# A change to a kernel

A Trainium2 kernel in Tile for eight cores. Each change is traced through the code before it is run; then its result is given, and at the end why.

## The inputs

From the reference program:

~~~python
kernel_name = 'mk_xattn_ffn_d1_seqx_r2_4f4bd9'
~~~

The reference program's inputs, by name, type and shape, before any split over the cores:

~~~text
x: bfloat16 [8, 512, 2048]
ctx_4096: bfloat16 [8, 512, 2048]
L0_ffn_A_w: bfloat16 [512, 2048]
L0_ffn_B_w: bfloat16 [2048, 512]
L0_ffn_Wq_w: bfloat16 [16, 2048]
L0_ffn_keys: bfloat16 [64, 16]
~~~

## The kernel

This version passes the check below.

~~~python
import ml_dtypes
import numpy as np
import concourse.bass as bass
import concourse.tile as tile
from concourse import mybir
from concourse.replica_groups import get_dma_mask_from_physical
from concourse.libnrt import PhysicalAddress, logical_to_physical_core_id
F32 = mybir.dt.float32
I32 = mybir.dt.int32
F16 = mybir.dt.float16
BF16 = mybir.dt.bfloat16
ACT = mybir.ActivationFunctionType
ALU = mybir.AluOpType
AX = mybir.AxisListType
N = 512
D = 2048
CH = ((0, 256), (512, 512), (1024, 512), (1536, 512), (256, 256))
NCH = len(CH)
RSC = 64.0
def input_shard_spec():
    return {
        "x": (("core_a", "core_b", "hbm"), None, None),
        "ctx_4096": (("core_a", "core_b", "hbm"), None, None),
    }
def _mats():
    j = np.arange(256)
    f = np.arange(256)
    th0 = 2 * np.pi * f / N
    fs = f.astype(np.float64)
    fs[0] = 256
    ths = 2 * np.pi * fs / N
    th1 = 2 * np.pi * (f + 0.5) / N
    fwd = np.stack(
        [
            np.cos(np.outer(j + 0.5, th0)),
            np.sin(np.outer(j + 0.5, ths)),
            np.cos(np.outer(j + 0.5, th1)),
            np.sin(np.outer(j + 0.5, th1)),
        ]
    )
    cn = -2 * fwd[2].sum(0)
    c0 = np.zeros(256)
    c0[0] = 512
    tau = np.concatenate([np.arange(255, -1, -1), np.arange(256, N)]) - 1.0
    ir = 2 * np.cos(np.outer(th0, tau))
    ir[0] = 1
    ii = -2 * np.sin(np.outer(ths, tau))
    ii[0] = -np.cos(np.pi * tau)
    ic = np.concatenate([ir, ii]) * 1024 / N
    u = 256.0 - np.arange(256)
    w = 32 / (2 * N)
    a1 = 2 * np.cos(np.outer(th0, u))
    a1[0] = 1
    a2 = -2 * np.sin(np.outer(th1, u))
    b1 = -2 * np.sin(np.outer(ths, u))
    b1[0] = 0
    b2 = 2 * np.cos(np.outer(th1, u))
    b1[:, 0] = 0
    b2[:, 0] = 0
    ny = np.cos(np.pi * u)
    fwd = fwd.reshape(4, 2, 128, 256).transpose(2, 0, 1, 3)
    ic = ic.reshape(4, 128, N).transpose(1, 0, 2)
    inv = np.stack([np.concatenate([a1, a2]), np.concatenate([b1, b2])]) * w
    inv = inv.reshape(2, 4, 128, 256).transpose(2, 0, 1, 3)
    rows = np.concatenate([c0, cn, ny * w])[None]
    eye = np.eye(128)
    sq = np.stack([eye, -eye], axis=1)
    sqb = np.stack([eye, eye[::-1]], axis=1)
    h = np.float16
    return (
        np.ascontiguousarray(fwd).astype(h),
        np.ascontiguousarray(ic).astype(h),
        np.ascontiguousarray(inv).astype(h),
        rows.astype(h),
        np.ascontiguousarray(sq).astype(h),
        np.ascontiguousarray(sqb).astype(ml_dtypes.bfloat16),
    )
def kernel(tc, ins, outs):
    nc = tc.nc
    x, ctx = ins["x"], ins["ctx_4096"]
    Aw, Bw, Wq, keys = (ins["L0_ffn_" + k] for k in ("A_w", "B_w", "Wq_w", "keys"))
    out = outs[0]
    V, S, T, G, Y_ = nc.vector, nc.scalar, nc.tensor, nc.gpsimd, nc.sync
    pid = Y_.partition_id()
    h_fwd, h_ic, h_inv, h_rows, h_sq, h_sqb = [nc.inline_tensor(m, name=f"cmat{i}") for i, m in enumerate(_mats())]
    with tc.sbuf_pool(name="cst", bufs=1) as cst:
        rows = cst.tile([1, 768], F16, name="rows")
        sq = cst.tile([128, 2, 128], F16, name="sq")
        sqb = cst.tile([128, 2, 128], BF16, name="sqb")
        x1 = cst.tile([128, 4, D], BF16, name="x1")
        RT = cst.tile([128, 16, 65], F16, name="RT")
        keysn = cst.tile([64, 16], BF16, name="keysn")
        keysT = cst.tile([16, 64], F16, name="keysT")
        st1 = cst.tile([128, 4, 4, 6], F32, name="st1")
        xT = cst.tile([128, 4, 16, 128], BF16, name="xT")
        avg = cst.tile([128, 128], F16, name="avg")
        am = cst.tile([128, N + 64], F16, name="am")
        mv1 = cst.tile([128, 4, 2], F32, name="mv1")
        mh = cst.tile([128, 4], F32, name="mh")
        rs1 = cst.tile([128, 4], F32, name="rs1")
        nb1 = cst.tile([128, 4], F32, name="nb1")
        Ib, Jb = sqb[:, 0], sqb[:, 1]
        phf = tc.sbuf_pool(name="phf", bufs=1, side="right")
        pf = phf.__enter__()
        ph1 = tc.sbuf_pool(name="ph1", bufs=1)
        p1 = ph1.__enter__()
        fwd = p1.tile([128, 4, 2, 256], F16, name="fwd")
        ic = p1.tile([128, 4, N], F16, name="ic")
        inv = p1.tile([128, 2, 4, 256], F16, name="inv")
        v511 = p1.tile([1, D], BF16, name="v511")
        cxt = []
        ci = cst.tile([128, 8], I32, name="ci")
        ci2 = cst.tile([128, 16], I32, name="ci2")
        xi = cst.tile([128, 2], I32, name="xi")
        G.iota(xi[:], pattern=[[-128, 2]], base=255, channel_multiplier=-1)
        G.iota(ci2[:], pattern=[[-1024, 2], [1, 8]], base=2032, channel_multiplier=-8)
        G.iota(ci[:], pattern=[[-512, 2], [1, 4]], base=1016, channel_multiplier=-4)
        def gather(dst, src, idx):
            G.indirect_dma_start(out=dst, out_offset=None, in_=src, in_offset=bass.IndirectOffsetOnAxis(ap=idx, axis=0))
        def load_ctx(c):
            c0, w = CH[c]
            t = pf.tile([128, 4, w], BF16, name="cx", bufs=2)
            src = ctx[0].rearrange("t (c w) -> (t c) w", w=w)
            idx, per = (ci, 4) if w == 512 else (ci2, 8)
            for a in range(2):
                n = 128 - a
                j = a * per + c0 // w
                gather(t[0:n, a], src, idx[0:n, j : j + 1])
            Y_.dma_start(out=t[127:128, 1], in_=ctx[0, 511:512, c0 : c0 + w])
            Y_.dma_start(out=t[:, 2:4], in_=ctx[0, 255:511, c0 : c0 + w].rearrange("(a p) c -> p a c", p=128))
            return t
        xmq = pf.tile([128, 2, D], BF16, name="xmq")
        Y_.dma_start(out=xmq[:, 0], in_=x[0, 256:384, :])
        Y_.dma_start(out=xmq[:, 1], in_=x[0, 384:512, :])
        gather(x1[:, 0], x[0], xi[:, 0:1])
        gather(x1[:, 1], x[0], xi[:, 1:2])
        cxt.append(load_ctx(0))
        Y_.dma_start(out=rows[:], in_=h_rows[:, :])
        Y_.dma_start(out=v511[:], in_=ctx[0, 511:512, :])
        Y_.dma_start(out=keysn[:], in_=keys[:, :])
        Y_.dma_start(out=sq[:], in_=h_sq[:, :, :])
        for o in range(2):
            Y_.dma_start(out=fwd[:, 2 * o : 2 * o + 2], in_=h_fwd[:, 2 * o : 2 * o + 2])
        cxt.append(load_ctx(1))
        Y_.dma_start(out=ic[:], in_=h_ic[:, :, :])
        Y_.dma_start(out=inv[:], in_=h_inv[:, :, :, :])
        Y_.dma_start(out=x1[0:1, 2], in_=x[0, 511:512, :])
        Y_.dma_start(out=x1[1:128, 2], in_=x[0, 256:383, :])
        Y_.dma_start(out=x1[:, 3], in_=x[0, 383:511, :])
        Y_.dma_start(out=sqb[:], in_=h_sqb[:, :, :])
        wqn = xT[0:16, 3].rearrange("p a b -> p (a b)")
        Y_.dma_start(out=wqn, in_=Wq[:, :])
        G.memset(mh[:], -0.5)
        G.memset(avg[:], 1.0 / D)
        G.memset(RT[:, :, 64:65], 1.0)
        pp = tc.psum_pool(name="pp", bufs=1, reuse_waits="tile")
        ps = pp.__enter__()
        def dft(dst, tag, ring, part, src, cs, scale, corr=None):
            m = 2 * ring + part
            def step(f):
                p = ps.tile([128, cs.stop - cs.start], F32, name=tag, bufs=2)
                fs = slice(f * 128, (f + 1) * 128)
                last = corr is None or (ring == 0 and f == 1)
                for k in range(2):
                    T.matmul(p[:], fwd[:, m, k, fs], src[:, k], start=(k == 0), stop=(k == 1 and last))
                if not last:
                    T.matmul(p[:], rows[0:1, 256 * ring + f * 128 : 256 * ring + (f + 1) * 128], v511[0:1, cs], start=False, stop=True)
                S.activation(dst[:, f], p[:], ACT.Copy, scale=scale)
            return [lambda: step(0), lambda: step(1)]
        def half(eng, tag, dst, a, b, c, d, add):
            t = (pf if tag == "ptmp" else p1).tile([128, 2, dst.shape[-1]], F16, name=tag, bufs=2)
            eng.tensor_mul(dst, a, b)
            eng.tensor_mul(t[:], c, d)
            (eng.tensor_add if add else eng.tensor_sub)(dst, dst, t[:])
        def xq(s):
            return x1[:, s] if s < 2 else xmq[:, s - 2]
        kk, Ps, cko = {}, {}, {}
        def keo(c):
            w, t = CH[c][1], cxt[c]
            ke = pf.tile([128, 2, w], F16, name="ke", bufs=2)
            ko = pf.tile([128, 2, w], F16, name="ko", bufs=2)
            E = V if c == 1 else G
            E.tensor_add(ke[:], t[:, 2:4], t[:, 0:2])
            E.tensor_sub(ko[:], t[:, 2:4], t[:, 0:2])
            cko[c] = ke, ko
        def kdft(c):
            c0, w = CH[c]
            cs = slice(c0, c0 + w)
            ke, ko = cko[c]
            kh = p1.tile([128, 9, w], F16, name="kh", bufs=3)
            Cp, Ck, Sk, Cn, Sn = kh[:, 0:3:2], kh[:, 1:3], kh[:, 3:5], kh[:, 5:7], kh[:, 7:9]
            kk[c] = Ck, Sk, Cp, Cn, Sn
            def fix():
                G.tensor_copy(kh[:, 0], kh[:, 1])
                G.tensor_copy(kh[0:1, 0], kh[0:1, 3])
                G.memset(kh[0:1, 3], 0.0)
            cc = dft(Ck, "mf", 0, 0, ke, cs, 1 / 32, corr=True)
            ss = dft(Sk, "mf", 0, 1, ko, cs, 1 / 32)
            s0 = ss[0]
            ss[0] = lambda: (s0(), fix())
            return cc + ss + dft(Cn, "mf", 1, 0, ke, cs, 1 / 32, corr=True) + dft(Sn, "mf", 1, 1, ko, cs, 1 / 32)
        def qpre(c):
            c0, w = CH[c]
            cs = slice(c0, c0 + w)
            qn = pf.tile([128, 4, w], F16, name="qn", bufs=1)
            for s in range(4):
                if c > 1 and s > 1:
                    S.activation(qn[:, s], xq(s)[:, cs], ACT.Identity, bias=nb1[:, s : s + 1], scale=rs1[:, s : s + 1])
                else:
                    V.tensor_scalar(qn[:, s], xq(s)[:, cs], rs1[:, s : s + 1], nb1[:, s : s + 1], ALU.mult, ALU.add)
            qe = pf.tile([128, 2, w], F16, name="qe", bufs=2)
            qo = pf.tile([128, 2, w], F16, name="qo", bufs=2)
            V.tensor_add(qe[:], qn[:, 2:4], qn[:, 0:2])
            ei = (V if c < 2 else G).tensor_sub(qo[:], qn[:, 2:4], qn[:, 0:2])
            qh = pf.tile([128, 2, 2, w], F16, name="qh", bufs=2)
            cko[c] = qe, qo, qh
            return ei
        def qdft(c):
            c0, w = CH[c]
            cs = slice(c0, c0 + w)
            qe, qo, qh = cko[c]
            return dft(qh[:, 0], "mf", 0, 0, qe, cs, 1 / 32) + dft(qh[:, 1], "mf", 0, 1, qo, cs, 1 / 32)
        def qprod(c):
            Ck, Sk, Cp, Cn, Sn = kk[c]
            qh = cko[c][2]
            P = p1.tile([128, 2, 2, CH[c][1]], F16, name="P", bufs=2)
            Ps[c] = P
            return [
                lambda: half(V, "ptmp", P[:, 0], qh[:, 0], Ck, qh[:, 1], Sk, True),
                lambda: half(V, "ptmp", P[:, 1], qh[:, 0], Sk, qh[:, 1], Cp, False),
            ]
        wts, tst = {}, {}
        def corr(c, i):
            cp = ps.tile([128, N], F32, name="cp", bufs=3)
            tst[c, i] = cp
            for k in range(4):
                T.matmul(cp[:], Ps[c][:, k // 2, k % 2, i * 128 : i * 128 + 128], ic[:, k], start=(k == 0), stop=(k == 3))
        def top(c, i):
            cp = tst[c, i]
            m16 = p1.tile([128, 16], F32, name="m16", bufs=3)
            scr = p1.tile([128, N], F32, name="scr", bufs=2)
            nb = p1.tile([128, 2], F32, name="sm", bufs=3)
            ew = p1.tile([128, N], F16, name="ew", bufs=3)
            V.max(m16[:, 0:8], cp[:])
            V.tensor_scalar(nb[:, 0:1], m16[:, 0:1], -1.0, None, ALU.mult)
            V.match_replace(scr[:], m16[:, 0:8], cp[:], -3.0e38)
            S.activation(ew[:], cp[:], ACT.Exp, bias=nb[:, 0:1])
            V.max(m16[:, 8:16], scr[:])
            tst[c, i] = cp, ew, m16, nb[:, 1:2]
        def maskw(c, i):
            cp, ew, m16, lz = tst[c, i]
            sg = p1.tile([128, N], F16, name="sg", bufs=3)
            dg = p1.tile([128, 2, 128], F16, name="dg", bufs=3)
            V.scalar_tensor_tensor(sg[:], cp[:], m16[:, 11:12], ew[:], ALU.is_ge, ALU.mult, accum_out=lz)
            V.reciprocal(lz, lz)
            S.activation(dg[:], sq[:], ACT.Copy, scale=lz)
            tst[c, i] = sg, dg
        def flip(c, i):
            sg, dg = tst[c, i]
            if i == 0:
                wts[c] = p1.tile([128, 4, CH[c][1]], F16, name="wt", bufs=2)
            wp = ps.tile([128, 4, 128], F32, name="wp", bufs=1)
            for o in range(2):
                for a in range(2):
                    M = sg[:, 256 + a * 128 : 384 + a * 128]
                    F = sg[:, a * 128 : a * 128 + 128]
                    T.matmul(wp[:, 2 * o + a], M, dg[:, 0], start=True, stop=False)
                    T.matmul(wp[:, 2 * o + a], F, dg[:, o], start=False, stop=True)
            S.activation(wts[c][:, :, i * 128 : i * 128 + 128], wp[:], ACT.Copy)
        bk = {}
        def wdft(c):
            c0, w = CH[c]
            cs = slice(c0, c0 + w)
            wt = wts[c]
            wh = p1.tile([128, 4, 2, w], F16, name="wh", bufs=2)
            bk[c] = wh
            r = []
            for ring in (1, 0):
                r += dft(wh[:, 2 * ring], "mb", ring, 0, wt[:, 0:2], cs, 1.0)
                r += dft(wh[:, 2 * ring + 1], "mb", ring, 1, wt[:, 2:4], cs, 1.0)
            return r
        def yprod(c):
            w = CH[c][1]
            Ck, Sk, Cp, Cn, Sn = kk[c]
            wh = bk[c]
            Y = p1.tile([128, 4, 2, w], F16, name="Y", bufs=2)
            bk[c] = Y
            zt = p1.tile([128, 2, w], F16, name="gtmp", bufs=2)
            return [
                lambda: G.tensor_mul(Y[:, 1], Cn, wh[:, 3]),
                lambda: half(V, "ytmp", Y[:, 3], Cn, wh[:, 2], Sn, wh[:, 3], True),
                lambda: G.tensor_mul(zt[:], Sn, wh[:, 2]),
                lambda: half(V, "ytmp", Y[:, 2], Cp, wh[:, 1], Sk, wh[:, 0], False),
                lambda: G.tensor_sub(Y[:, 1], Y[:, 1], zt[:]),
                lambda: half(V, "ytmp", Y[:, 0], Ck, wh[:, 0], Sk, wh[:, 1], True),
            ]
        def inverse(c):
            c0, w = CH[c]
            Y = bk[c]
            tab = p1.tile([128, 2, 2, w], F16, name="tab", bufs=2)
            bk[c] = tab
            def step(ab, i):
                isl = slice(i * 128, (i + 1) * 128)
                pa = ps.tile([128, w], F32, name="mb", bufs=2)
                if ab == 0:
                    T.matmul(pa[:], rows[0:1, 512 + i * 128 : 640 + i * 128], Y[0:1, 2, 0], start=True, stop=False)
                for k in range(4):
                    T.matmul(pa[:], inv[:, ab, k, isl], Y[:, 2 * ab + k // 2, k % 2], start=(k == 0 and ab == 1), stop=(k == 3))
                S.activation(tab[:, ab, i], pa[:], ACT.Copy)
            return [lambda ab=ab, i=i: step(ab, i) for ab in (1, 0) for i in range(2)]
        def finish(c):
            c0, w = CH[c]
            cs = slice(c0, c0 + w)
            tab = bk[c]
            ts = p1.tile([128, 2, w], F16, name="ts", bufs=1)
            V.tensor_add(ts[:], tab[:, 0], tab[:, 1])
            V.tensor_sub(tab[:, 0], tab[:, 0], tab[:, 1])
            (V if c >= NCH - 2 else G).tensor_copy(tab[0:1, 0, 0], v511[0:1, cs])
            V.tensor_add(x1[:, 0:2, cs], x1[:, 0:2, cs], ts[:])
            V.tensor_add(x1[:, 2:4, cs], x1[:, 2:4, cs], tab[:, 0])
        def turn(c, groups=((0, 1), (2, 3)), pool=None, tag="mf"):
            c0, w = CH[c]
            nk = w // 128
            for rr in groups:
                nr = len(rr)
                tp = (pool or ps).tile([128, nr, nk, 128], BF16, name=tag, bufs=2)
                for i, r in enumerate(rr):
                    for k in range(nk):
                        ch = c0 + k * 128
                        T.transpose(tp[:, i, k], x1[:, r, ch : ch + 128], Jb if r < 2 else Ib)
                S.copy(xT[:, rr[0] : rr[0] + nr, c0 // 128 : c0 // 128 + nk], tp[:])
        late = [CH[-1][0] // 128 + i for i in range(CH[-1][1] // 128)]
        KO = [k for k in range(16) if k not in late] + late
        hd = {}
        def scores(r, ks):
            sp = hd[r][0]
            for k in ks:
                T.matmul(sp[:, 128:256], xT[:, r, k], xT[:, r, k], start=(k == KO[0]), stop=False)
                T.matmul(sp[:, 0:65], xT[:, r, k], RT[:, k], start=False, stop=(k == KO[-1]))
        def zs(r, ks):
            zp = hd[r][1]
            for n in range(4):
                for k in ks:
                    T.matmul(
                        zp[:, n],
                        AT[:, k, n * 128 : (n + 1) * 128],
                        xT[:, r, k],
                        start=(n == 0 and k == KO[0]),
                        stop=(n == 3 and k == KO[-1]),
                    )
        def centre(src, n, o):
            p = ps.tile([128, n], F32, name="mf", bufs=2)
            for k in range(16):
                T.matmul(p[:], avg[:], src[:, k, 0:n], start=(k == 0), stop=(k == 15))
            S.activation(am[:, o : o + n], p[:], ACT.Copy)
            m = am[:, o : o + n].unsqueeze(1)
            st = 1024 // n
            late_k = (2, 12, 14, 10)
            return [
                lambda k=k: (G if n == N and k in late_k else V).tensor_sub(
                    src[:, k : k + st, 0:n], src[:, k : k + st, 0:n], m.to_broadcast([128, st, n])
                )
                for k in range(0, 16, st)
            ]
        with tc.high_priority():
            sq1 = cst.tile([128, 2, 2], F32, name="sq1")
            for i, s in enumerate((3,)):
                jk = pf.tile([128, 4, 512], F16, name="qn", bufs=1)
                S.activation(jk[:].rearrange("p a b -> p (a b)"), xq(s), ACT.Copy, accum_out=sq1[:, i, 0:1])
                jk = pf.tile([128, 4, 512], F16, name="qn", bufs=1)
                S.activation(jk[:].rearrange("p a b -> p (a b)"), xq(s), ACT.Square, accum_out=sq1[:, i, 1:2])
            for s in (2, 0, 1):
                for g in range(4):
                    V.bn_stats(st1[:, s, g], xq(s)[:, g * 512 : (g + 1) * 512])
                V.bn_aggr(mv1[:, s], st1[:, s])
            for i, s in enumerate((3,)):
                V.tensor_scalar(mv1[:, s], sq1[:, i], 1.0 / D, None, ALU.mult)
                m2 = cst.tile([128, 1], F32, name="m2", bufs=2)
                V.tensor_mul(m2[:], mv1[:, s, 0:1], mv1[:, s, 0:1])
                V.tensor_sub(mv1[:, s, 1:2], mv1[:, s, 1:2], m2[:])
            V.tensor_scalar(rs1[:], mv1[:, :, 1], 1e-5, None, ALU.add)
            powi = G.tensor_tensor(rs1[:], rs1[:], mh[:], op=ALU.pow)
            nbi = V.scalar_tensor_tensor(nb1[:], mv1[:, :, 0], -1.0, rs1[:], ALU.mult, ALU.mult)
        def run(steps):
            for f in steps:
                f()
        def span(steps, i, n):
            return steps[len(steps) * i // n : len(steps) * (i + 1) // n]
        def router_weights():
            kp = ps.tile([16, 64], BF16, name="wp", bufs=1)
            T.transpose(kp[:], keysn[:], Ib[0:64, 0:64])
            V.tensor_copy(keysT[:], kp[:])
            for g in range(2):
                rp = ps.tile([128, 8, 64], F32, name="cp", bufs=3)
                for k in range(8):
                    ch = (g * 8 + k) * 128
                    T.matmul(rp[:, k], wqn[:, ch : ch + 128], keysT[:], start=True, stop=True)
                S.activation(RT[:, g * 8 : g * 8 + 8, 0:64], rp[:], ACT.Copy, scale=RSC)
        def load_weights():
            phf.__exit__(None, None, None)
            phw = tc.sbuf_pool(name="phw", bufs=1, side="right", reuse_waits="tile")
            pw = phw.__enter__()
            AT = pw.tile([128, 16, N], BF16, name="AT")
            BT = pw.tile([128, 4, D], BF16, name="BT")
            Y_.dma_start_transpose(out=AT[:], in_=Aw[:, :])
            Y_.dma_start_transpose(out=BT[:], in_=Bw[:, :])
            return phw, AT, BT
        if True:
            keo(0)
            with tc.issue_after(powi.ins):
                run(kdft(0))
            qi = qpre(0)
            run(qdft(0))
            run(qprod(0))
            with tc.issue_after(qi.ins):
                keo(1)
            for c in range(NCH - 1):
                nt = CH[c][1] // 128
                nxt, prv = c + 1 < NCH, c > 0
                if c == 0:
                    corr(c, 0)
                ks = kdft(c + 1) if nxt else []
                ws = wdft(c - 1) if prv else []
                ys, qs, iv, qp = [], [], [], []
                for i in range(nt):
                    if i + 1 < nt:
                        corr(c, i + 1)
                    top(c, i)
                    if i == 0:
                        run(ws)
                        run(ks[:2])
                    if i == nt // 2 - 1:
                        run(ks[2:])
                        if prv:
                            ys = yprod(c - 1)
                            run(ys[:2])
                        if nxt:
                            qpre(c + 1)
                            qs = qdft(c + 1)
                    if i == nt // 2:
                        run(qs)
                        run(ys[2:4])
                    if i > 0:
                        flip(c, i - 1)
                    if i == nt - 1:
                        run(ys[4:])
                        if nxt:
                            qp = qprod(c + 1)
                            run(qp[:1])
                        if prv:
                            iv = inverse(c - 1)
                            run(iv[:2])
                    maskw(c, i)
                run(qp[1:])
                run(iv[2:])
                flip(c, nt - 1)
                if nxt:
                    corr(c + 1, 0)
                if prv:
                    finish(c - 1)
                    turn(c - 1)
                if c == 0:
                    router_weights()
                if c + 2 < NCH:
                    with tc.issue_after(powi.ins):
                        cxt.append(load_ctx(c + 2))
                        keo(c + 2)
                if c + 2 == NCH:
                    phw, AT, BT = load_weights()
            c = NCH - 1
            corr(c, 1)
            top(c, 0)
            ws = wdft(c - 1)
            run(ws[:4])
            top(c, 1)
            run(ws[4:])
            maskw(c, 0)
            maskw(c, 1)
            flip(c, 0)
            flip(c, 1)
            ys = yprod(c - 1)
            run(ys)
            run(wdft(c))
            ca = centre(RT, 64, N) + centre(AT, N, 0)
            iv = inverse(c - 1)
            run(iv)
            run(yprod(c))
            run(ca)
            finish(c - 1)
            turn(c - 1, ((0, 1),))
            run(inverse(c))
            hd[0] = (
                ps.tile([128, 256], F32, name="cp", bufs=3),
                ps.tile([128, 4, 128], F32, name="cp", bufs=3),
            )
            scores(0, KO[:10])
            zs(0, KO[:5])
            finish(c)
            turn(c, ((0,),))
            scores(0, KO[10:])
            turn(c - 1, ((2, 3),))
            zs(0, KO[5:])
        pp.__exit__(None, None, None)
        ph1.__exit__(None, None, None)
        with (
            tc.sbuf_pool(name="ph2", bufs=1, reuse_waits="tile") as p2,
            tc.psum_pool(name="pq", bufs=1, reuse_waits="tile") as pq,
        ):
            quarters = [(0, 512), (512, 1024), (1024, 1536), (1536, 2048)]
            order = (0, 2, 1, 3)
            pieces = {r: quarters for r in order}
            pieces[0] = [(0, 256), (256, 512)] + quarters[1:]
            land = {(r, lo): p2.tile([128, 7, hi - lo], BF16, name=f"land{r}_{lo}") for r in order for lo, hi in pieces[r]}
            lands = [t[:] for t in land.values()]
            os = [p2.tile([128, D], BF16, name=f"o{r}") for r in range(4)]
            mv2 = p2.tile([128, 4, 4], F32, name="mv2")
            t0 = pq.tile([128, 1, 2, 128], BF16, name="op", bufs=2)
            z1 = pq.tile([128, 4, 128], F32, name="zp", bufs=2)
            queue, held = [], []
            def ffn(r, between):
                sp, zp = hd[r]
                zf = p2.tile([128, 4, 128], F32, name="zf", bufs=1)
                S.copy(zf[:], zp[:])
                sc = p2.tile([128, 3, 64], F32, name="scs", bufs=2)
                m8 = p2.tile([128, 20], F32, name="m8", bufs=2)
                jk = p2.tile([128, 128], F32, name="jk", bufs=1)
                sqs, nm, rr, r2 = (mv2[:, r, i : i + 1] for i in range(4))
                V.tensor_scalar(nm, sp[:, 64:65], -RSC * RSC / D / D, None, ALU.mult)
                V.tensor_tensor_reduce(jk[:], sp[:, 128:256], Ib, RSC * RSC / D, RSC * RSC * 1e-5, ALU.mult, ALU.add, sqs)
                V.scalar_tensor_tensor(rr, sp[:, 64:65], nm, sqs, ALU.mult, ALU.add)
                G.tensor_tensor(rr, rr, mh[:, 0:1], op=ALU.pow)
                V.max(m8[:, 0:8], sp[:, 0:64])
                V.tensor_scalar(sc[:, 0], sp[:, 0:64], m8[:, 0:1], None, ALU.subtract)
                V.match_replace(sc[:, 1], m8[:, 0:8], sp[:, 0:64], -3.0e38)
                V.max(m8[:, 8:16], sc[:, 1])
                S.activation(sc[:, 2], sc[:, 0], ACT.Exp, scale=rr)
                V.tensor_scalar(r2, rr, 2.0 * RSC, None, ALU.mult)
                V.scalar_tensor_tensor(sc[:, 1], sp[:, 0:64], m8[:, 15:16], sc[:, 2], ALU.is_ge, ALU.mult, accum_out=m8[:, 17:18])
                V.reciprocal(m8[:, 18:19], m8[:, 17:18])
                ge = p2.tile([128, 64, 8], BF16, name="ge", bufs=2)
                V.tensor_scalar(ge[:], sc[:, 1].unsqueeze(2).to_broadcast([128, 64, 8]), m8[:, 18:19], r2, ALU.mult, ALU.mult)
                gp = pq.tile([128, 4, 128], F32, name="gp", bufs=1)
                gef = ge[:].rearrange("p e r -> p (e r)")
                for n in range(4):
                    T.matmul(gp[:, n], gef[:, n * 128 : (n + 1) * 128], Ib, start=True, stop=True)
                if r == 0:
                    turn(NCH - 1, ((2,), (1,), (3,)), pq, "op")
                zg = p2.tile([128, 4, 128], BF16, name="zg", bufs=2)
                V.tensor_mul(zg[:], zf[:], gp[:])
                o = os[r]
                for q in range(4):
                    op = pq.tile([128, 512], F32, name="oq" if q % 3 == 1 else "op", bufs=1 if q % 3 == 1 else 2)
                    cuts = [c for c in pieces[r] if c[0] // 512 == q]
                    for lo, hi in cuts:
                        po = op[:, lo - q * 512 : hi - q * 512]
                        for n in range(4):
                            T.matmul(po, zg[:, n], BT[:, n, lo:hi], start=(n == 0), stop=(n == 3 and r >= 2))
                        if r < 2:
                            T.matmul(po, Jb, x1[:, r, lo:hi], start=False, stop=True)
                            S.copy(o[:, lo:hi], po)
                        else:
                            V.tensor_add(o[:, lo:hi], po, x1[:, r, lo:hi])
                        send(o[:, lo:hi], land[r, lo])
                        queue.append((o[:, lo:hi].unsqueeze(1), slice(0, 1), r, slice(lo, hi)))
                        held.append((land[r, lo][:], slice(1, 8), r, slice(lo, hi)))
                        if r > 0 or q >= 1:
                            queue.append(held.pop(0))
                        for st in queue:
                            store(*st)
                        queue.clear()
                    if q == 1:
                        between()
                for st in held:
                    store(*st)
                held.clear()
            def store(src, ranks, r, cols):
                if r < 2:
                    parts = [(0, 128, 128 - 128 * r)]
                elif r == 3:
                    parts = [(0, 128, 383)]
                else:
                    parts = [(0, 1, 511), (1, 112, 256), (113, 15, 368)]
                for p0, n, t0 in parts:
                    Y_.dma_start(
                        out=out[ranks, t0 : t0 + n, cols].rearrange("b t c -> t b c"),
                        in_=src[p0 : p0 + n],
                        cond=(pid == 0),
                    )
            sent = [0]
            def send(src, dst):
                sem = cc.sems[sent[0]]
                for arm in tc.SwitchCoreId([mybir.EngineType.Pool], n=256):
                    rank = arm.logical % 8
                    l0 = arm.logical - rank
                    pas = [
                        PhysicalAddress.from_phys(logical_to_physical_core_id(l0 + k, arm.node_id_4), node_id=arm.node_id_4)
                        for k in range(8)
                    ]
                    pa = pas[0]
                    masks = [get_dma_mask_from_physical(p.phys, pa.phys) for p in pas]
                    if rank == 0:
                        if sent[0] == 0:
                            cc.wait_entry_barrier(synchronizes=lands)
                        cc.wait_inc(sem, sum(m.bit_count() for m in masks[1:]), acquire=[dst[:]])
                    else:
                        cc.remote_dma(
                            dst[:, rank - 1],
                            src,
                            remote_sem=sem,
                            pid=pa.pnc,
                            routing_id=pa.rid,
                            local_sem=cc.sems[len(lands)],
                            dma_engine_mask=masks[rank],
                        )
                        if sent[0] == len(lands) - 1:
                            cc.wait_inc(cc.sems[len(lands)], masks[rank].bit_count() * len(lands), acquire_for_writing=[t[:] for t in os])
                sent[0] += 1
            with tc.collective(replica_groups=[list(range(8))], shared_outs=lands, sems=len(lands) + 1) as cc:
                for r, nx in zip(order, order[1:] + (None,)):
                    if nx is None:
                        ffn(r, lambda: None)
                        break
                    hd[nx] = (
                        pq.tile([128, 256], F32, name="sc", bufs=2),
                        pq.tile([128, 4, 128], F32, name="zp", bufs=2) if r else z1,
                    )
                    ffn(r, lambda: scores(nx, KO))
                    zs(nx, KO)
        phw.__exit__(None, None, None)
~~~

## The check

Each version is built for the chip and then run in the instruction-level simulator with its race detector on. The run must end, and the outputs must be finite and agree with the reference within bounds. A version can fail by a data race, a semaphore race, a deadlock, NaN or inf, wrong values, a read of memory that it has not written, or a refusal by the build. The simulator fills memory that was never written with NaN and refuses most reads of bytes that still belong to an earlier tile. Tile gives a tile its slot at its first write; tiles of one tag take their slots in the order in which the code first writes them, while other ready work may be reordered; a deadlock over slots is found when the kernel is built.

## Change 1, to the kernel above

~~~diff
--- before.py
+++ after.py
@@ -92,9 +92,9 @@
         keysn = cst.tile([64, 16], BF16, name="keysn")
         keysT = cst.tile([16, 64], F16, name="keysT")
         st1 = cst.tile([128, 4, 4, 6], F32, name="st1")
-        xT = cst.tile([128, 4, 16, 128], BF16, name="xT")
+        xT = cst.tile([128, 4, 16, 129], BF16, name="xT")
         avg = cst.tile([128, 128], F16, name="avg")
-        am = cst.tile([128, N + 64], F16, name="am")
+        am = cst.tile([128, 64], F16, name="am")
         mv1 = cst.tile([128, 4, 2], F32, name="mv1")
         mh = cst.tile([128, 4], F32, name="mh")
         rs1 = cst.tile([128, 4], F32, name="rs1")
@@ -148,10 +148,11 @@
         Y_.dma_start(out=x1[1:128, 2], in_=x[0, 256:383, :])
         Y_.dma_start(out=x1[:, 3], in_=x[0, 383:511, :])
         Y_.dma_start(out=sqb[:], in_=h_sqb[:, :, :])
-        wqn = xT[0:16, 3].rearrange("p a b -> p (a b)")
-        Y_.dma_start(out=wqn, in_=Wq[:, :])
+        wqn = xT[0:16, 3]
+        Y_.dma_start(out=wqn[:, :, 0:128], in_=Wq[:, :].rearrange("r (a b) -> r a b", b=128))
         G.memset(mh[:], -0.5)
-        G.memset(avg[:], 1.0 / D)
+        G.memset(avg[:], 1.0 / 64)
+        G.memset(xT[:, 0, :, 128:129], 1.0)
         G.memset(RT[:, :, 64:65], 1.0)
         pp = tc.psum_pool(name="pp", bufs=1, reuse_waits="tile")
         ps = pp.__enter__()
@@ -328,40 +329,38 @@
                     for k in range(nk):
                         ch = c0 + k * 128
                         T.transpose(tp[:, i, k], x1[:, r, ch : ch + 128], Jb if r < 2 else Ib)
-                S.copy(xT[:, rr[0] : rr[0] + nr, c0 // 128 : c0 // 128 + nk], tp[:])
+                S.copy(xT[:, rr[0] : rr[0] + nr, c0 // 128 : c0 // 128 + nk, 0:128], tp[:])
         late = [CH[-1][0] // 128 + i for i in range(CH[-1][1] // 128)]
         KO = [k for k in range(16) if k not in late] + late
         hd = {}
         def scores(r, ks):
             sp = hd[r][0]
             for k in ks:
-                T.matmul(sp[:, 128:256], xT[:, r, k], xT[:, r, k], start=(k == KO[0]), stop=False)
-                T.matmul(sp[:, 0:65], xT[:, r, k], RT[:, k], start=False, stop=(k == KO[-1]))
+                xk = xT[:, r, k, 0:128]
+                T.matmul(sp[:, 128:256], xk, xk, start=(k == KO[0]), stop=False)
+                T.matmul(sp[:, 0:65], xk, RT[:, k], start=False, stop=(k == KO[-1]))
+        def zt(r, n):
+            sp, zp = hd[r]
+            if r > 0:
+                return zp[:, n]
+            return zp[:, n] if n < 3 else sp[:, 256:385]
         def zs(r, ks):
-            zp = hd[r][1]
+            nt = 128 if r > 0 else 129
             for n in range(4):
                 for k in ks:
                     T.matmul(
-                        zp[:, n],
+                        zt(r, n),
                         AT[:, k, n * 128 : (n + 1) * 128],
-                        xT[:, r, k],
+                        xT[:, r, k, 0:nt],
                         start=(n == 0 and k == KO[0]),
-                        stop=(n == 3 and k == KO[-1]),
+                        stop=(n >= (3 if r > 0 else 2) and k == KO[-1]),
                     )
-        def centre(src, n, o):
-            p = ps.tile([128, n], F32, name="mf", bufs=2)
+        def centre():
+            p = ps.tile([128, 64], F32, name="mf", bufs=2)
             for k in range(16):
-                T.matmul(p[:], avg[:], src[:, k, 0:n], start=(k == 0), stop=(k == 15))
-            S.activation(am[:, o : o + n], p[:], ACT.Copy)
-            m = am[:, o : o + n].unsqueeze(1)
-            st = 1024 // n
-            late_k = (2, 12, 14, 10)
-            return [
-                lambda k=k: (G if n == N and k in late_k else V).tensor_sub(
-                    src[:, k : k + st, 0:n], src[:, k : k + st, 0:n], m.to_broadcast([128, st, n])
-                )
-                for k in range(0, 16, st)
-            ]
+                T.matmul(p[:], avg[:], RT[:, k, 0:64], start=(k == 0), stop=(k == 15))
+            S.activation(am[:], p[:], ACT.Copy, scale=64.0 / D)
+            V.tensor_sub(RT[:, :, 0:64], RT[:, :, 0:64], am[:].unsqueeze(1).to_broadcast([128, 16, 64]))
         with tc.high_priority():
             sq1 = cst.tile([128, 2, 2], F32, name="sq1")
             for i, s in enumerate((3,)):
@@ -393,8 +392,7 @@
             for g in range(2):
                 rp = ps.tile([128, 8, 64], F32, name="cp", bufs=3)
                 for k in range(8):
-                    ch = (g * 8 + k) * 128
-                    T.matmul(rp[:, k], wqn[:, ch : ch + 128], keysT[:], start=True, stop=True)
+                    T.matmul(rp[:, k], wqn[:, g * 8 + k, 0:128], keysT[:], start=True, stop=True)
                 S.activation(RT[:, g * 8 : g * 8 + 8, 0:64], rp[:], ACT.Copy, scale=RSC)
         def load_weights():
             phf.__exit__(None, None, None)
@@ -481,17 +479,16 @@
             ys = yprod(c - 1)
             run(ys)
             run(wdft(c))
-            ca = centre(RT, 64, N) + centre(AT, N, 0)
             iv = inverse(c - 1)
             run(iv)
             run(yprod(c))
-            run(ca)
+            centre()
             finish(c - 1)
             turn(c - 1, ((0, 1),))
             run(inverse(c))
             hd[0] = (
-                ps.tile([128, 256], F32, name="cp", bufs=3),
-                ps.tile([128, 4, 128], F32, name="cp", bufs=3),
+                ps.tile([128, 512], F32, name="cp", bufs=3),
+                ps.tile([128, 3, 129], F32, name="cp", bufs=3),
             )
             scores(0, KO[:10])
             zs(0, KO[:5])
@@ -513,18 +510,24 @@
             land = {(r, lo): p2.tile([128, 7, hi - lo], BF16, name=f"land{r}_{lo}") for r in order for lo, hi in pieces[r]}
             lands = [t[:] for t in land.values()]
             os = [p2.tile([128, D], BF16, name=f"o{r}") for r in range(4)]
-            mv2 = p2.tile([128, 4, 4], F32, name="mv2")
+            mv2 = p2.tile([128, 4, 5], F32, name="mv2")
+            asum = p2.tile([128, 4], F32, name="asum")
             t0 = pq.tile([128, 1, 2, 128], BF16, name="op", bufs=2)
             z1 = pq.tile([128, 4, 128], F32, name="zp", bufs=2)
             queue, held = [], []
             def ffn(r, between):
                 sp, zp = hd[r]
-                zf = p2.tile([128, 4, 128], F32, name="zf", bufs=1)
-                S.copy(zf[:], zp[:])
                 sc = p2.tile([128, 3, 64], F32, name="scs", bufs=2)
                 m8 = p2.tile([128, 20], F32, name="m8", bufs=2)
                 jk = p2.tile([128, 128], F32, name="jk", bufs=1)
-                sqs, nm, rr, r2 = (mv2[:, r, i : i + 1] for i in range(4))
+                sqs, nm, rr, r2, mu = (mv2[:, r, i : i + 1] for i in range(5))
+                V.tensor_scalar(mu, sp[:, 64:65], -64.0 / D, None, ALU.mult)
+                dmu = p2.tile([128, 128], F16, name="dmu", bufs=1)
+                V.tensor_scalar(dmu[:], sq[:, 0], mu, None, ALU.mult)
+                mp = pq.tile([128, 128], F32, name="gp", bufs=1)
+                T.matmul(mp[:], avg[:], dmu[:], start=True, stop=True)
+                mub = p2.tile([128, 128], F32, name="mub", bufs=1)
+                S.copy(mub[:], mp[:])
                 V.tensor_scalar(nm, sp[:, 64:65], -RSC * RSC / D / D, None, ALU.mult)
                 V.tensor_tensor_reduce(jk[:], sp[:, 128:256], Ib, RSC * RSC / D, RSC * RSC * 1e-5, ALU.mult, ALU.add, sqs)
                 V.scalar_tensor_tensor(rr, sp[:, 64:65], nm, sqs, ALU.mult, ALU.add)
@@ -545,6 +548,12 @@
                     T.matmul(gp[:, n], gef[:, n * 128 : (n + 1) * 128], Ib, start=True, stop=True)
                 if r == 0:
                     turn(NCH - 1, ((2,), (1,), (3,)), pq, "op")
+                if r == 0:
+                    V.tensor_copy(asum[:, 0:3], zp[:, :, 128])
+                    V.tensor_copy(asum[:, 3:4], sp[:, 384:385])
+                zf = p2.tile([128, 4, 128], F32, name="zf", bufs=1)
+                for n in range(4):
+                    V.scalar_tensor_tensor(zf[:, n], mub[:], asum[:, n : n + 1], zt(r, n)[:, 0:128], ALU.mult, ALU.add)
                 zg = p2.tile([128, 4, 128], BF16, name="zg", bufs=2)
                 V.tensor_mul(zg[:], zf[:], gp[:])
                 o = os[r]
~~~

### Trace

1. Hunks in order.
 - `xT` rows go from 128 to 129 bf16 columns, and `am` shrinks to [128, 64].
 - `wqn` becomes a 3-D view, and its DMA fills `0:128`.
 - `avg` becomes 1/64, and a memset puts 1.0 in `xT[:, 0, :, 128:129]`.
 - `turn` copies into `0:128`, and `scores` reads `0:128`.
 - New `zt` and `zs`: for r=0, blocks 0..2 go to `zp` ([128,3,129]) and block 3 to `sp[:, 256:385]`.
 - `centre` handles RT only, and AT is no longer centred.
 - `router_weights` slices change, the call of `centre` moves, and the `hd[0]` shapes change.
 - `ffn`: `mv2` is wider; `asum`, `dmu`, `mub` and `mp` (tag "gp") are new; `zf` is formed late, by four vector operations.

2. Algebra. The old result was sum over d of (A − sumA/D)·x, which equals z − asum·mean. The new one: `RT[:, :, 64:65]` is 1.0, so `sp[:, 64:65]` is the token sum s. `mu` = −64·s/D, and `dmu` is `sq[:, 0]` (the identity) scaled per partition. `mp[i, j]` = sum over p of avg[p,i]·dmu[p,j] = mu_j/64 = −mean_j on every row. `zf[:, n]` = mub·asum[n] + z, and `asum[p, n]` is the sum of AT column n·128+p, from the ones column. The sign and the axis agree. The fp16 rounding of `dmu` costs about 2^-11 of the mean term, which is small.

3. RT centring. p = sum/64, and the scale 64/D gives sum/D. The old code gave sum/D from 1/D weights. The subtraction covers [128, 16, 64], and column 64 stays 1.0. The old list for n=64 also had a single operation (st = 16). `centre()` precedes `scores(0, ...)`, the first reader of the centred RT.

4. Who writes `xT` before it is read? Column 128 is read only for r=0 (`nt = 128 if r > 0 else 129`), and the memset writes it on all 128 partitions for every k. For r=1..3 column 128 is never read. `wqn` reads `0:128` of 16 partitions, written by the DMA; the later turn of r=3 overwrites that region after the router matmuls, a tracked dependency. Row starts at k·258 bytes are multiples of 2, which is all that the Trainium skill's SBUF page asks of a bf16 operand. `S.copy` writes [128, 2, 4, 128], three free dimensions, inside the four-pair layout described there.

5. Bank sizes. `zp` 3·129·4 = 1548 B and `sp` 512·4 = 2048 B each fit one bank. Block 3 ends at column 385, and `sp[:, 384:385]` is its column 128. Blocks of `zp` start at 0, 516 and 1032 B, all multiples of 4.

6. Do the accumulation flags survive block 3 living in the `sp` bank? `late` = [2, 3], and KO = 0,1,4..15,2,3. The first scores matmul, at k=0, has start=True and clears the bits of the whole `sp` bank. Next come `sp[:, 0:65]` and further k, all start=False. `zs(0, KO[:5])` then runs n=0 k=0 with start=True, which clears only the `zp` bank; n=1 and n=2 overwrite where bits are clear; n=3 k=0 writes `sp[:, 256:385]` with clear bits, so it overwrites, then adds for k=1,4,5,6. No later start=True hits either bank: `scores(0, KO[10:])` has no k=0, and `zs(0, KO[5:])` has none. The columns 0:65, 128:256 and 256:385 are disjoint.

7. `scores` sets stop at k=3 on `sp`, and afterwards `zs` adds 11 more k to block 3 with start=False. The Trainium skill's PSUM page says that the last flag acts as no flag, so the sums continue. The final matmul of n=3 carries stop, and n=2 closes `zp`. The order of start and later matmuls in `sp` rests on the same same-bank tracking that orders `sp[:, 0:65]` behind the starting matmul.

8. Could reading `sp` in `ffn(0)` race with block 3? The reads follow `zs(0, KO[5:])` in the code and touch the same tile and bank, which Tile serializes between two engines. No matmul writes `sp` afterwards.

9. Deadlock suspicion: `sp` and `zp` of r=0 now live until `zf`, and `zf` needs `mp` in tag "gp". If "gp" lay on a bank of `cp`, the wait would be circular. Old tags in order of first tile: mf (0-1), cp (2-4), wp (5), mb (6-7). New pool: `t0` op (0-1), `z1` zp (2-3), then `hd[2]` sc (4-5), gp (6), oq (7). So gp lies over `mb`, last used by `inverse(c)`, whose release depends on nothing here. Counting tags by first write instead gives gp bank 0, an `mf` slot, also free of `cp`.

10. Other first writes in `ffn(0)` before `zf`: the "op" tiles of `turn`. `zf` does not depend on them, so even an overlap only delays them. `sc` is written in `between()` at q == 1 and `z1` in `zs(2, KO)`, both after `zf` in code order.

11. Tag "gp" with one buffer: `mp` is written, copied to `mub` and released; then `gp` is written and released at `zg`. For the next r, `mp` waits for the previous `zg`. No cycle arises. `zf`, `dmu` and `mub` with one buffer each follow the same straight chain.

12. Operand rules. `scalar_tensor_tensor` has `mub` and the scalar in SBUF and one PSUM tensor, which is within the one-PSUM-input limit. All operands start at partition 0, so quadrants match. `mp` has fp16 on both sides with an F32 output. The GpSimd engine does the memset in SBUF only.

13. `asum` is written only at r == 0, four columns, from `zp[:, :, 128]` ([128, 3]) and `sp[:, 384:385]`. Since `order` starts at 0, r=2,1,3 read it later. For r>0, `zt(r, n)[:, 0:128]` is the full block of a [128, 4, 128] tile.

14. Space: `xT` +128 B, `am` −1024 B, `dmu` +256, `mub` +512, and `asum` and `mv2` a few tens. The sum in the last phase is about neutral, and earlier phases shrink.

15. No fault was found. The riskiest access is block 3 of r=0 in the scores bank; it is closed by `start=(k == KO[0])` coming once and first on `sp`. The second is `mp` on "gp" while `sp` lives, closed by the tag order fixed by `t0` and `z1`. The forecast is that the version passes.

Verdict before the run: it passes the check (chance of passing: 85 in 100).

### Result

The version deadlocked.

~~~text
concourse.bass_interp.DeadlockException: Deadlock detected!
Core 0, ins I-1729, BassTilePoolBoundary (release boundary of pool pp) from kernel.py::500 deadlocked waiting for instruction I-1810, InstTensorScalarPtr from kernel.py::556 to complete in instruction I-1729
Core 0, ins I-1729, BassTilePoolBoundary (release boundary of pool pp) from kernel.py::500 deadlocked waiting for instruction I-1811, InstTensorScalarPtr from kernel.py::556 to complete in instruction I-1729
Core 0, ins I-1729, BassTilePoolBoundary (release boundary of pool pp) from kernel.py::500 deadlocked waiting for instruction I-7392, BassTileRelease from test.py::544 to start in instruction I-1729
Core 0, ins I-1729, BassTilePoolBoundary (release boundary of pool pp) from kernel.py::500 deadlocked waiting for instruction I-7393, BassTileRelease from test.py::544 to start in instruction I-1729
Core 0, ins I-1734, BassTilePoolBoundary (alloc boundary of pool pq) from kernel.py::504 deadlocked waiting for instruction I-1729, BassTilePoolBoundary (release boundary of pool pp) from kernel.py::500 to start in instruction I-1734
Core 0, ins I-1773, InstMatmult from kernel.py::528 deadlocked waiting for instruction I-1734, BassTilePoolBoundary (alloc boundary of pool pq) from kernel.py::504 to complete in instruction I-1773
Core 0, ins I-1775, Inst
~~~

## Trying a fix

The message names three links. The release boundary of `pp` (I-1729, line 500) waits for I-1810 and I-1811, both line 556, the `zf` operation of `ffn(0)`. The alloc boundary of `pq` (I-1734) waits for I-1729. I-1773, line 528, the `mp` matmul, waits for I-1734. The rest is cut. The change closes the circle: line 556 reads `mub`, copied from `mp`, a `pq` tile, and also reads `pp` tiles. Before, `zf` left `zp` without `pq`. The repair must finish every read of `pp` without a result from `pq`: copy all blocks and `asum` out first, then correct `zf` in SBUF. The `mp` chain moves behind the last score read, so that `S.copy(mub...)` cannot stand before the `Exp` that this read needs.

~~~diff
--- before.py
+++ after.py
@@ -525,8 +525,12 @@
                 dmu = p2.tile([128, 128], F16, name="dmu", bufs=1)
                 V.tensor_scalar(dmu[:], sq[:, 0], mu, None, ALU.mult)
-                mp = pq.tile([128, 128], F32, name="gp", bufs=1)
-                T.matmul(mp[:], avg[:], dmu[:], start=True, stop=True)
-                mub = p2.tile([128, 128], F32, name="mub", bufs=1)
-                S.copy(mub[:], mp[:])
+                zf = p2.tile([128, 4, 128], F32, name="zf", bufs=1)
+                if r == 0:
+                    S.copy(zf[:, 0:3], zp[:, :, 0:128])
+                    S.copy(zf[:, 3], sp[:, 256:384])
+                    V.tensor_copy(asum[:, 0:3], zp[:, :, 128])
+                    V.tensor_copy(asum[:, 3:4], sp[:, 384:385])
+                else:
+                    S.copy(zf[:], zp[:])
                 V.tensor_scalar(nm, sp[:, 64:65], -RSC * RSC / D / D, None, ALU.mult)
                 V.tensor_tensor_reduce(jk[:], sp[:, 128:256], Ib, RSC * RSC / D, RSC * RSC * 1e-5, ALU.mult, ALU.add, sqs)
@@ -543,4 +547,8 @@
                 ge = p2.tile([128, 64, 8], BF16, name="ge", bufs=2)
                 V.tensor_scalar(ge[:], sc[:, 1].unsqueeze(2).to_broadcast([128, 64, 8]), m8[:, 18:19], r2, ALU.mult, ALU.mult)
+                mp = pq.tile([128, 128], F32, name="gp", bufs=1)
+                T.matmul(mp[:], avg[:], dmu[:], start=True, stop=True)
+                mub = p2.tile([128, 128], F32, name="mub", bufs=1)
+                S.copy(mub[:], mp[:])
                 gp = pq.tile([128, 4, 128], F32, name="gp", bufs=1)
                 gef = ge[:].rearrange("p e r -> p (e r)")
@@ -549,10 +557,6 @@
                 if r == 0:
                     turn(NCH - 1, ((2,), (1,), (3,)), pq, "op")
-                if r == 0:
-                    V.tensor_copy(asum[:, 0:3], zp[:, :, 128])
-                    V.tensor_copy(asum[:, 3:4], sp[:, 384:385])
-                zf = p2.tile([128, 4, 128], F32, name="zf", bufs=1)
                 for n in range(4):
-                    V.scalar_tensor_tensor(zf[:, n], mub[:], asum[:, n : n + 1], zt(r, n)[:, 0:128], ALU.mult, ALU.add)
+                    V.scalar_tensor_tensor(zf[:, n], mub[:], asum[:, n : n + 1], zf[:, n], ALU.mult, ALU.add)
                 zg = p2.tile([128, 4, 128], BF16, name="zg", bufs=2)
                 V.tensor_mul(zg[:], zf[:], gp[:])
~~~

Every read of `sp` and `zp` in `ffn(0)` now precedes the first `pq` write in code and needs none of its results, so `pp` can be released. The in-place operation on `zf` covers identical elements, and no tile is added. `mp` still precedes `gp` in their one slot. The remaining risk is a second fault hidden so far, chiefly the accumulation flags of block 3 in the score bank or the numerical bounds. Chance of passing: 83 in 100.

The patched version stopped with an error in the simulator.

~~~text
concourse.bass_interp.WorkerFailure: Worker process crashed during simulation: 1 (exit code 1), 2 (exit code 1), 3 (exit code 1), 4 (exit code 1), 5 (exit code 1), 6 (exit code 1), 7 (exit code 1), 8 (exit code 1)
Worker 1 raised RuntimeError: I-1718: start=False matmul into cp_1611 outside an open accumulation group in that PSUM bank (none started, already stopped, or the data belongs to another group): missing start=True?
(The other workers' errors are in this exception's `raised`, and on stderr.)
~~~

### A second try, on top of the first

The deadlock of the first run is gone, so its cause held; a second fault that it hid now shows. I-1718 is a `start=False` matmul into tag "cp" whose group was already stopped. The first run numbered the boundary of `pp` I-1729; with consecutive numbers the 11 matmuls of n=3 in `zs(0, KO[5:])` are I-1718 to I-1728, so I-1718 is likely the first, at k=6. They write `sp[:, 256:385]`. `scores(0, KO[10:])` comes before them and sets `stop` at k=3, which closes the group of the whole bank. The change moved block 3 into `sp` but left that stop in place; step 7 let it pass as harmless on the chip. For r=0 only the last matmul of n=3 may stop `sp`. For r>0 nothing follows `scores` in its bank, so its stop stays.

~~~diff
--- before.py
+++ after.py
@@ -339,5 +339,5 @@
                 xk = xT[:, r, k, 0:128]
                 T.matmul(sp[:, 128:256], xk, xk, start=(k == KO[0]), stop=False)
-                T.matmul(sp[:, 0:65], xk, RT[:, k], start=False, stop=(k == KO[-1]))
+                T.matmul(sp[:, 0:65], xk, RT[:, k], start=False, stop=(r > 0 and k == KO[-1]))
         def zt(r, n):
             sp, zp = hd[r]
~~~

The group in `sp` opens at k=0 of `scores(0, KO[:10])` and now stays open through 32 score matmuls and 16 of block 3, closing at n=3, k=3. The group in `zp` still closes at n=2, k=3. Reads of `sp` follow in code and wait for its bank, so none should meet an open group. Queue order must keep scores ahead of the closing matmul; what remains is mainly the numerical bounds. Chance of passing: 86 in 100.

The patched version passed the check.

The run confirms both causes for the check; nothing ran on a chip. Early copies cure the pool cycle. The later `stop` edit satisfies only the check's group tracking, since the chip treats that flag as none. "I-1718 is likely the first, at k=6" is wrong: KO[5] is 7. Given up: correcting `zf` straight from PSUM, and starting `mp` before the score reads; that move was never tested alone.

## Why change 1 failed

The rule behind the deadlock is read from the first message: a `pq` matmul waits for the alloc boundary of its whole pool, and that boundary for the release boundary of `pp`. No bank is named. The link that closes the circle, from line 556 back to `mp` through `mub`, is read from the code, since the rest of the message is not printed. Before the change these lines were safe because `S.copy(zf[:], zp[:])` and every read of `sp` for r = 0 needed no `pq` result.

The second fault had its own rule, read from the second message: in this kernel the check wants each `start=False` matmul inside an open accumulation group of its PSUM bank, and a `stop` closes that group. Before the change no matmul followed the stop of `scores` in the bank of `sp`, because all four blocks of `zs` went to `zp`. The chip differs: the Trainium skill's PSUM page says that `last_mm` behaves like no flag, so the sum itself would have continued there.

On a chip. The build stops while the instructions are being ordered, so no program exists and nothing reaches a chip.

The trace in hindsight. Step 9 went wrong. It said "If "gp" lay on a bank of `cp`, the wait would be circular" and closed the question by counting banks. It assumed, without checking, that a `pq` tile waits only for the earlier tile on its own bank. Step 11 looked for a cycle only inside "gp", and step 15 leaned on "the tag order fixed by `t0` and `z1`", which protects nothing here.

The printed code gave a sign: `pp.__exit__` stands before `pq` is opened, yet `ffn(0)` still reads `pp` tiles.

Step 7 saw the second fault's place. Its account of the flag holds for the chip, but it took the chip's rule for the check's. In the kernel before the change, the stop of `scores` and that of `zs` each come last in their own bank, which was the sign to keep. Step 7 also leans on an order between matmuls: two TensorE instructions on one PSUM bank get queue order only. That played no part in either failure. The recounts in steps 5 and 6 hold.

To carry over. When a change makes any reader of a tile from a closed PSUM pool depend on a tile of the pool opened after it, follow the wait through the two pool boundaries. Different banks do not break the cycle that the first message shows, even with `reuse_waits="tile"`. When a change moves matmuls into another tile's bank, recount `stop` as well as `start` over that whole bank.
